# A change to a kernel

A Trainium2 kernel in raw Bass. Each change is traced through the code before it is run; then its result is given, and at the end why.

## The kernel

This version passes the check below. Lines that stand in the diff are not repeated here, as marked.

~~~python
from contextlib import ExitStack
import concourse.bass as bass
# ... lines 3 to 8 stand in the diff
AX_X = mybir.AxisListType.X
P = 128
EPS = 1e-5
def live(count):
    return not isinstance(count, int) or count > 0
def flamingo_gated_block(nc, x, ctx, g_xattn, g_ffn, Wq, Wk, Wv, Wskip, signs, scale, out):
    B, C, N = x.shape
    M = ctx.shape[2]
    PAIRS = B * C // P
    NT = N // P
    LAST = PAIRS - 1
    WARM_UP = 7
    assert 2 * C == P and M == P and N == 4 * P and PAIRS % 2 == 0 and PAIRS >= 8
    x_pairs = x.rearrange("(t b) c n -> (b c) t n", b=2)
    ctx_pairs = ctx.rearrange("(t b) c m -> (b c) t m", b=2)
    out_pairs = out.rearrange("(t b) c n -> (b c) t n", b=2)
    halves = [slice(0, C), slice(C, 2 * C)]
    with ExitStack() as stack:
        def sbuf(name, shape, dtype=F32):
            return stack.enter_context(nc.sbuf_tensor(name, shape, dtype))
        def bank(name, shape):
            return stack.enter_context(nc.psum_tensor(name, shape, F32))
        def sem(name):
            return stack.enter_context(nc.semaphore(name))
        ident = sbuf("ident", [P, P])
        minus_half = sbuf("minus_half", [P, 2])
        wq_sb = sbuf("wq_sb", [C, C])
        wk_sb = sbuf("wk_sb", [C, C])
        wskip_twice = sbuf("wskip_twice", [C, 2, C])
        wv_twice = sbuf("wv_twice", [C, 2, C])
        gates = sbuf("gates", [P, 4])
        tanh_gates = sbuf("tanh_gates", [P, 2])
# ... lines 41 to 54 stand in the diff
        probs = sbuf("probs", [P, 2, 2, NT, M])
        probs_t = sbuf("probs_t", [P, 2, 2, N])
        moments = sbuf("moments", [P, 2, 6])
        mean_var = sbuf("mean_var", [P, 2, 2])
        var_eps = sbuf("var_eps", [P, 2])
        minus_mean = sbuf("minus_mean", [P, 2])
        rstd = sbuf("rstd", [P, 2])
        shift = sbuf("shift", [P, 2])
        x1_normed = sbuf("x1_normed", [P, NT, P])
        turned_hi = sbuf("turned_hi", [P, NT, P], F16)
        turned_lo = sbuf("turned_lo", [P, NT, P], F16)
        ps_scores = [bank(f"ps_scores{b}", [P, NT, M]) for b in range(2)]
        ps_probs_t = [bank(f"ps_probs_t{b}", [P, N]) for b in range(2)]
        ps_attn = bank("ps_attn", [P, N])
        ps_turned = bank("ps_turned", [P, NT, P])
        ps_ffn = bank("ps_ffn", [P, N])
        ps_kv = bank("ps_kv", [P, 4, P])
        ps_late_ffn = [b[:, :, :].rearrange("p k m -> p (k m)") for b in (ps_scores[0], ps_scores[1], ps_kv)]
        ps_last_turned = ps_probs_t[0][:, :].rearrange("p (k m) -> p k m", k=NT)
        last_halves = [slice(0, N // 2), slice(N // 2, N)]
        setup_banks = [b[:, 0, :] for b in (ps_scores[0], ps_turned)] + [ps_probs_t[1][:, 0:C]]
        score_w_loaded = sem("score_w_loaded")
# ... lines 77 to 82 stand in the diff
        consts_set = sem("consts_set")
        ident_ready = sem("ident_ready")
        tanh_ready = sem("tanh_ready")
# ... lines 86 to 91 stand in the diff
        kv_made = sem("kv_made")
        attn_made = sem("attn_made")
# ... lines 94 to 101 stand in the diff
        lo_ready = sem("lo_ready")
        x_measured = sem("x_measured")
        x1_ready = sem("x1_ready")
        x1_measured = sem("x1_measured")
        out_ready = sem("out_ready")
        x1_normed_ready = sem("x1_normed_ready")
        scores_made = sem("scores_made")
        max_ready = sem("max_ready")
        exp_ready = sem("exp_ready")
        inv_ready = sem("inv_ready")
        probs_ready = sem("probs_ready")
        probs_turned = sem("probs_turned")
        aggregated = sem("aggregated")
        stats_ready = sem("stats_ready")
        rstd_made = sem("rstd_made")
        norm_ready = sem("norm_ready")
# ... lines 118 to 126 stand in the diff
            def load_x(t, par):
                if live(t - 1):
                    sp.wait_ge(x_measured, t - 1)
                sp.dma_start(x_all[:, t, :], x_pairs[:, t, :]).then_inc(x_loaded[par], 16)
            def load_ctx(t, par):
# ... lines 132 to 140 stand in the diff
            load_x(0, 0)
            sp.dma_start(wk_sb[:, :], Wk).then_inc(score_w_loaded, 16)
            sp.dma_start(wq_sb[:, :], Wq).then_inc(score_w_loaded, 16)
            load_ctx(0, 0)
            load_x(1, 1)
            twice = [C, 2, C]
            sp.dma_start(wv_twice[:, :, :], Wv[:, None, :].broadcast_to(twice)).then_inc(w_loaded, 16)
# ... lines 148 to 163 stand in the diff
                sp.dma_start(out_pairs[:, LAST, cols], x_all[:, LAST, cols]).then_inc(stored, 16)
# ... lines 165 to 205 stand in the diff
                turned, ready = ((turned_hi, hi_ready), (turned_lo, lo_ready))[part]
                pe.wait_ge(ready, t + 1)
                for k in range(NT):
                    mm = pe.matmul(sums_to[:, cols], turned[:, k, :], signs_sb[:, k, cols],
                                   start=part == 0 and k == 0, stop=part == 1 and k == NT - 1)
                mm.then_inc(made, 1)
            def ffn(t):
                if live(t):
                    pe.wait_ge(out_ready, t)
                ffn_part(t, 0, ps_ffn, head_used)
                ffn_part(t, 1, ps_ffn, ffn_made)
# ... lines 217 to 223 stand in the diff
                    mm = pe.transpose(ps_probs_t[b][:, j * P:(j + 1) * P], probs[:, par, b, j, :], ident[:, :])
                mm.then_inc(probs_turned, 1)
            def turn_x1(t, turned=ps_turned):
                pe.wait_ge(x1_normed_ready, t + 1)
                for k in range(NT):
                    mm = pe.transpose(turned[:, k, :], x1_normed[:, k, :], ident[:, :])
                mm.then_inc(x1_turned, 1)
            def step(t, par, peeled=True):
                now = not peeled or 0 <= t < PAIRS
                before = not peeled or 1 <= t <= PAIRS
                if now:
                    scores(t, 0, par)
                if before:
# ... lines 237 to 278 stand in the diff
            for t in range(3, 5):
                step(t, t % 2)
            with pe.Fori(5, PAIRS - 2, 2) as t:
                for odd in range(2):
                    step(t + odd, (1 + odd) % 2, peeled=False)
            scores(LAST, 0, 1)
            turn_probs(LAST - 1, 1, 0)
            scores(LAST, 1, 1)
            ffn(LAST - 3)
            values(LAST - 1, 0)
            turn_probs(LAST, 0, 1)
            turn_x1(LAST - 2)
            turn_probs(LAST, 1, 1)
            skip(LAST, 1)
            values(LAST, 1)
            pe.wait_ge(out_ready, LAST - 2)
            ffn_part(LAST - 2, 0, ps_ffn, head_used)
            pe.wait_ge(lo_ready, LAST - 1)
            turn_x1(LAST - 1)
            ffn_part(LAST - 2, 1, ps_ffn, ffn_made)
            ffn_part(LAST - 1, 0, ps_late_ffn[0], head_used)
            turn_x1(LAST, ps_last_turned)
            ffn_part(LAST - 1, 1, ps_late_ffn[0], ffn_made)
            for part, made in enumerate((head_used, ffn_made)):
                for sums_to, cols in zip(ps_late_ffn[1:], last_halves):
                    ffn_part(LAST, part, sums_to, made, cols)
        @block.scalar
        def _(act):
            def head(t, turned=ps_turned):
                act.wait_ge(x1_turned, t + 1)
                if live(t):
                    act.wait_ge(head_used, t)
                nc.scalar.activation(turned_hi[:, :, :], turned[:, :, :], ACT.Copy).then_inc(hi_ready, 1)
            def exponentials(t, b, par):
                act.wait_ge(max_ready, 2 * t + b + 1)
                for j in range(NT):
# ... lines 315 to 329 stand in the diff
                    act.wait_ge(attn_made, t - 1)
                nc.scalar.activation(probs_t[:, par, 0, :], ps_probs_t[0][:, :], ACT.Copy).then_inc(probs_t0_ready, 1)
            def step(t, par, peeled=True):
# ... lines 333 to 367 stand in the diff
            head(LAST - 2)
            head(LAST - 1)
            act.wait_ge(lo_ready, LAST)
            head(LAST, ps_last_turned)
        @block.vector
        def _(dve):
            def rest(t, turned=ps_turned):
                dve.wait_ge(hi_ready, t + 1)
                if live(t):
                    dve.wait_ge(ffn_made, t)
                nc.vector.tensor_tensor(turned_lo[:, :, :], turned[:, :, :], turned_hi[:, :, :],
                                        ALU.subtract).then_inc(lo_ready, 1)
            def maxima(t, b):
                dve.wait_ge(scores_made, 2 * t + b + 1)
                nc.vector.tensor_reduce(minus_max[:, b, :], ps_scores[b][:, :, :], AX_X, ALU.max,
                                        negate=True).then_inc(max_ready, 1)
            def measure_x(t, par):
                dve.wait_ge(x_loaded[par], 16 * (t // 2 + 1) if isinstance(t, int) else (t - par) * 8 + 16)
                nc.vector.bn_stats(moments[:, 0, :], x_all[:, t, :]).then_inc(x_measured, 1)
            def residual(t, par):
                if live(t - 1) and par < 2:
                    dve.wait_ge(out_ready, t - 1)
                dve.wait_ge(attn_made, t + 1)
                nc.vector.tensor_tensor(x1[:, par, :], ps_attn[:, :], x_all[:, t, :], ALU.add).then_inc(x1_ready, 1)
            def measure_x1(t, par):
                dve.wait_ge(x1_ready, t + 1)
                nc.vector.bn_stats(moments[:, 1, :], x1[:, par, :]).then_inc(x1_measured, 1)
# ... lines 395 to 415 stand in the diff
                dve.wait_ge(exp_ready, 2 * t + b + 1)
                nc.vector.reciprocal(inv_sums[:, b, :], sums[:, b, :]).then_inc(inv_ready, 1)
            def result(t, par, product=ps_ffn):
                dve.wait_ge(ffn_made, t + 1)
                nc.vector.scalar_tensor_tensor(out=x_all[:, t, :], in0=product[:, :], scalar=ffn_gain[:, 0:1],
                                               in1=x1[:, par, :], op0=ALU.mult, op1=ALU.add).then_inc(out_ready, 1)
            def copy_probs(t, par):
                dve.wait_ge(probs_turned, 2 * t + 2)
                if live(t - 1):
                    dve.wait_ge(attn_made, t - 1)
                nc.vector.tensor_copy(probs_t[:, par, 1, :], ps_probs_t[1][:, :]).then_inc(probs_t1_ready, 1)
            def step(t, par, peeled=True):
                now = not peeled or 0 <= t < PAIRS
                before = not peeled or 1 <= t <= PAIRS
                if now:
                    maxima(t, 0)
                if before:
                    copy_probs(t - 1, 1 - par)
# ... lines 434 to 441 stand in the diff
                    residual(t - 1, 1 - par)
                if now:
                    invert(t, 1)
                if before:
                    measure_x1(t - 1, 1 - par)
                if not peeled or 2 <= t <= PAIRS + 1:
                    rest(t - 2)
                if not peeled or t <= PAIRS:
                    statistics(t)
# ... lines 451 to 491 stand in the diff
            maxima(LAST, 1)
            invert(LAST, 0)
            result(LAST - 3, 0)
            invert(LAST, 1)
            residual(LAST - 1, 0)
            measure_x1(LAST - 1, 0)
            statistics(LAST)
            copy_probs(LAST, 1)
            rest(LAST - 2)
# ... lines 501 to 507 stand in the diff
            rest(LAST - 1)
            result(LAST - 2, 1)
            rest(LAST, ps_last_turned)
            result(LAST - 1, 0, ps_late_ffn[0])
            for k, cols in enumerate(last_halves):
                dve.wait_ge(ffn_made, LAST + 1 + k)
                nc.vector.scalar_tensor_tensor(out=x_all[:, LAST, cols], in0=ps_late_ffn[1 + k][:, cols],
                                               scalar=ffn_gain[:, 0:1], in1=x1[:, 2, cols], op0=ALU.mult,
                                               op1=ALU.add).then_inc(out_ready, 1)
        @block.gpsimd
# ... lines 518 to 533 stand in the diff
                nc.gpsimd.tensor_scalar(x1_normed[:, :, :].rearrange("p k n -> p (k n)"), x1[:, par, :],
                                        rstd[:, 1:2], shift[:, 1:2], ALU.mult, ALU.add).then_inc(x1_normed_ready, 1)
            def divide(t, b, par):
                pool.wait_ge(inv_ready, 2 * t + b + 1)
# ... lines 538 to 547 stand in the diff
                    normalize_x1(t - 1, 1 - par)
            nc.gpsimd.memset(ident[:, :], 0.0).then_inc(ident_ready, 1)
            pool.wait_ge(ident_ready, 1)
            nc.gpsimd.affine_select(out=ident[:, :], in_=ident[:, :], compare_op=ALU.not_equal, fill=1.0, base=0,
                                    pattern=[[-1, P]], channel_multiplier=1).then_inc(ident_ready, 1)
# ... lines 553 to 580 stand in the diff
def kernel(**inputs):
    import numpy as np
    import concourse.bacc as bacc
    from concourse.bass_utils import run_bass_kernel_spmd as run
    nc = bacc.Bacc("TRN2", target_bir_lowering=False, num_devices=1)
    arrays, args = {}, []
    for name in _INS:
        a = np.ascontiguousarray(inputs[name])
        arrays[f"in_{name}"] = a
        args.append(nc.dram_tensor(f"in_{name}", a.shape, mybir.dt.from_np(a.dtype), kind="ExternalInput").ap())
    shape = inputs["x"].shape
    args.append(nc.dram_tensor("out", shape, F32, kind="ExternalOutput").ap())
    flamingo_gated_block(nc, *args)
    return run(nc, [arrays], core_ids=[0]).results[0]["out"]
~~~

## The check

Each version is built for the chip and then run in the instruction-level simulator with its race detector on. The run must end, and the outputs must be finite and agree with the reference within bounds. A version can fail by a data race, a semaphore race, a deadlock, NaN or inf, wrong values, a read of memory that it has not written, or a refusal by the build. The simulator fills memory that was never written with NaN and refuses most reads of bytes that still belong to an earlier tile.

## Change 1, to the kernel above

~~~diff
--- before.py
+++ after.py
@@ -3,6 +3,7 @@
 from concourse import mybir
 F32 = mybir.dt.float32
 F16 = mybir.dt.float16
+BF16 = mybir.dt.bfloat16
 U8 = mybir.dt.uint8
 ALU = mybir.AluOpType
 ACT = mybir.ActivationFunctionType
@@ -41,14 +42,21 @@
         ffn_gain = sbuf("ffn_gain", [P, 1])
         signs_raw = sbuf("signs_raw", [P, NT, N], U8)
         signs_sb = sbuf("signs_sb", [P, NT, N], F16)
-        score_w = sbuf("score_w", [P, P])
-        skip_w = sbuf("skip_w", [P, P])
+        score_w = sbuf("score_w", [P, 2, P])
         value_w = sbuf("value_w", [P, P])
+        skip_w = sbuf("skip_w", [P, C])
+        skip_rest = sbuf("skip_rest", [P, 2, C])
+        skip_parts = sbuf("skip_parts", [P, 3, C], BF16)
         x_all = sbuf("x_all", [P, PAIRS, N])
         ctx_in = sbuf("ctx_in", [P, 2, M])
-        keys_values = sbuf("keys_values", [P, 2, 2, P])
+        first_keys = sbuf("first_keys", [P, 2, M])
+        key_parts = sbuf("key_parts", [P, 2, 3, 2, M], BF16)
+        values_sb = sbuf("values_sb", [P, 2, P])
         up = sbuf("up", [P, 2, N])
+        up_parts = sbuf("up_parts", [P, 2, 2, N], F16)
+        stacks = sbuf("stacks", [P, 2, 2, N], F16)
         x1 = sbuf("x1", [P, 3, N])
+        key_rest = sbuf("key_rest", [P, 2, M])
         minus_max = sbuf("minus_max", [P, 2, NT])
         sums = sbuf("sums", [P, 2, NT])
         inv_sums = sbuf("inv_sums", [P, 2, NT])
@@ -77,6 +85,7 @@
         w_loaded = sem("w_loaded")
         gates_loaded = sem("gates_loaded")
         signs_loaded = sem("signs_loaded")
+        stacks_loaded = [sem(f"stacks_loaded{k}") for k in range(2)]
         x_loaded = [sem(f"x_loaded{k}") for k in range(2)]
         ctx_loaded = [sem(f"ctx_loaded{k}") for k in range(2)]
         stored = sem("stored")
@@ -86,6 +95,7 @@
         gain_ready = sem("gain_ready")
         w_products = sem("w_products")
         w_ready = sem("w_ready")
+        skip_split = sem("skip_split")
         first_keys_made = sem("first_keys_made")
         first_keys_ready = sem("first_keys_ready")
         signs_ready = sem("signs_ready")
@@ -94,8 +104,15 @@
         head_used = sem("head_used")
         ffn_made = sem("ffn_made")
         x1_turned = sem("x1_turned")
-        kv_ready = sem("kv_ready")
+        values_ready = sem("values_ready")
+        stacks_free = sem("stacks_free")
         up_ready = sem("up_ready")
+        up_hi_ready = sem("up_hi_ready")
+        up_lo_ready = sem("up_lo_ready")
+        keys_hi_ready = sem("keys_hi_ready")
+        key_rest_made = sem("key_rest_made")
+        keys_mid_ready = sem("keys_mid_ready")
+        keys_lo_ready = sem("keys_lo_ready")
         hi_ready = sem("hi_ready")
         probs_t0_ready = sem("probs_t0_ready")
         probs_t1_ready = sem("probs_t1_ready")
@@ -118,9 +135,11 @@
         moments_seen = sem("moments_seen")
         norm_seen = sem("norm_seen")
         block = stack.enter_context(nc.Block())
+        def stacks_count(t, par):
+            return 64 * (t // 2 + 1) if isinstance(t, int) else (t - par) * 32 + 64
         def norms_in(t):
             if isinstance(t, int):
-                return slice(0 if t + 2 < PAIRS else 1, 2 if t >= 1 else 1)
+                return slice(0 if t + 3 < PAIRS else 1, 2 if t >= 1 else 1)
             return slice(0, 2)
         @block.sync
         def _(sp):
@@ -132,9 +151,14 @@
                 if live(t - 1):
                     sp.wait_ge(kv_made, t - 1)
                 sp.dma_start(ctx_in[:, par, :], ctx_pairs[:, t, :]).then_inc(ctx_loaded[par], 16)
-            def load(t, par):
-                load_x(t, par)
-                load_ctx(t, par)
+            def stack(t, par):
+                done = t + 1
+                sp.wait_ge(stacks_free, done)
+                sp.wait_ge(up_lo_ready, done)
+                for part in range(2):
+                    for b in range(2):
+                        sp.dma_start(stacks[halves[part], par, b, :],
+                                     up_parts[halves[b], par, part, :]).then_inc(stacks_loaded[par], 16)
             def store(t):
                 sp.wait_ge(out_ready, t + 1)
                 sp.dma_start(out_pairs[:, t, :], x_all[:, t, :]).then_inc(stored, 16)
@@ -148,16 +172,29 @@
             sp.dma_start(wskip_twice[:, :, :], Wskip[:, None, :].broadcast_to(twice)).then_inc(w_loaded, 16)
             load_ctx(1, 1)
             sp.dma_start(signs_raw[:, :, :], signs.rearrange("(k p) f -> p k f", p=P)).then_inc(signs_loaded, 16)
-            LAG = 7
-            for t in range(2, LAG):
-                load(t, t % 2)
-            with sp.Fori(LAG, PAIRS - 2, 2) as t:
+            load_x(2, 0)
+            load_x(3, 1)
+            stack(0, 0)
+            load_ctx(2, 0)
+            load_x(4, 0)
+            stack(1, 1)
+            def step(t, par, peeled=True):
+                if not peeled or t + 2 < PAIRS:
+                    stack(t + 2, par)
+                if not peeled or t + 5 < PAIRS:
+                    load_x(t + 5, 1 - par)
+                if not peeled or t + 3 < PAIRS:
+                    load_ctx(t + 3, 1 - par)
+                if not peeled or t >= 4:
+                    store(t - 4)
+            for t in range(0, 4):
+                step(t, t % 2)
+            with sp.Fori(4, PAIRS - 6, 2) as t:
                 for odd in range(2):
-                    load(t + odd, (LAG + odd) % 2)
-                    store(t + odd - LAG)
-            for t in range(PAIRS - 1, PAIRS):
-                load(t, t % 2)
-            for t in range(LAST - LAG, LAST):
+                    step(t + odd, odd, peeled=False)
+            for t in range(PAIRS - 6, PAIRS - 2):
+                step(t, t % 2)
+            for t in range(LAST - 5, LAST):
                 store(t)
             for k, cols in enumerate(last_halves):
                 sp.wait_ge(out_ready, LAST + 1 + k)
@@ -165,41 +202,56 @@
             sp.wait_ge(stored, 16 * (PAIRS + 1))
         @block.tensor
         def _(pe):
+            def keys(par):
+                for b in range(2):
+                    mm = pe.matmul(ps_kv[:, b, :], score_w[:, b, :], ctx_in[:, par, :], start=True, stop=True)
+                return mm
+            def values_of_ctx(par):
+                pe.matmul(ps_kv[:, 2, :], ctx_in[:, par, :], value_w[:, :], start=True, stop=True).then_inc(kv_made, 1)
             def kv(t, par):
                 pe.wait_ge(ctx_loaded[par], 16 * (t // 2 + 1) if isinstance(t, int) else (t - par) * 8 + 16)
-                if live(t):
-                    pe.wait_ge(kv_ready, t)
-                pe.matmul(ps_kv[:, 0, :], score_w[:, :], ctx_in[:, par, :], start=True, stop=True)
-                pe.matmul(ps_kv[:, 1, :], ctx_in[:, par, :], value_w[:, :], start=True, stop=True).then_inc(kv_made, 1)
-            def first_keys():
+                if isinstance(t, int) and t == 2:
+                    pe.wait_ge(first_keys_ready, 2)
+                else:
+                    pe.wait_ge(values_ready, t)
+                keys(par)
+                values_of_ctx(par)
+            def keys_of_pair_0():
                 pe.wait_ge(ctx_loaded[0], 16)
                 pe.wait_ge(w_ready, 1)
-                pe.matmul(ps_kv[:, 0, :], score_w[:, :], ctx_in[:, 0, :], start=True, stop=True).then_inc(first_keys_made, 1)
-            def first_values():
-                pe.wait_ge(w_ready, 3)
-                pe.matmul(ps_kv[:, 1, :], ctx_in[:, 0, :], value_w[:, :], start=True, stop=True).then_inc(kv_made, 1)
+                keys(0).then_inc(first_keys_made, 1)
+            def values_of_pair_0():
+                pe.wait_ge(w_ready, 2)
+                values_of_ctx(0)
             def keep_warm(count):
                 for _ in range(count):
                     pe.matmul(ps_ffn[:, 0:P], ident[:, :], ident[:, :], start=True, stop=True)
             def scores(t, b, par):
                 if b == 0:
+                    pe.wait_ge(stacks_loaded[par], stacks_count(t, par))
+                    pe.wait_ge(keys_lo_ready, t - 1)
+                pe.wait_ge(exp_ready, 2 * t + b - 1)
+                for j in range(NT):
+                    for part in range(3):
+                        mm = pe.matmul(ps_scores[b][:, j, :], stacks[:, par, b, j * P:(j + 1) * P],
+                                       key_parts[:, par, part, b, :], start=part == 0, stop=part == 2)
+                mm.then_inc(scores_made, 1)
+            def first_scores(t, b, par):
+                if b == 0:
                     pe.wait_ge(up_ready, t + 1)
-                    if live(t):
-                        pe.wait_ge(kv_ready, t + 1)
-                    else:
-                        pe.wait_ge(first_keys_ready, 1)
+                    pe.wait_ge(first_keys_ready, t + 1)
                 if live(2 * t + b - 1):
                     pe.wait_ge(exp_ready, 2 * t + b - 1)
                 half = halves[b]
                 for j in range(NT):
                     mm = pe.matmul(ps_scores[b][:, j, :], up[half, par, j * P:(j + 1) * P],
-                                   keys_values[half, par, 0, :], start=True, stop=True)
+                                   first_keys[half, par, :], start=True, stop=True)
                 mm.then_inc(scores_made, 1)
             def values(t, par):
                 pe.wait_ge(probs_t0_ready, t + 1)
                 pe.wait_ge(probs_t1_ready, t + 1)
                 for b, half in enumerate(halves):
-                    mm = pe.matmul(ps_attn[half, :], keys_values[:, par, 1, half], probs_t[:, par, b, :],
+                    mm = pe.matmul(ps_attn[half, :], values_sb[:, par, half], probs_t[:, par, b, :],
                                    start=False, stop=True, skip_group_check=True)
                 mm.then_inc(attn_made, 1)
             def ffn_part(t, part, sums_to, made, cols=slice(0, N)):
@@ -217,7 +269,11 @@
             def skip(t, par):
                 if live(t):
                     pe.wait_ge(x1_ready, t)
-                pe.matmul(ps_attn[:, :], skip_w[:, :], up[:, par, :], start=True, stop=False, skip_group_check=True)
+                for part in range(3):
+                    for b, half in enumerate(halves):
+                        mm = pe.matmul(ps_attn[half, :], skip_parts[:, part, :], stacks[:, par, b, :],
+                                       start=part == 0, stop=False, skip_group_check=True)
+                mm.then_inc(stacks_free, 1)
             def turn_probs(t, b, par):
                 pe.wait_ge(probs_ready, 2 * t + b + 1)
                 for j in range(NT):
@@ -237,42 +293,46 @@
                     turn_probs(t - 1, 1, 1 - par)
                 if now:
                     scores(t, 1, par)
+                if not peeled or t + 1 < PAIRS:
+                    kv(t + 1, 1 - par)
                 if not peeled or t >= 3:
                     ffn(t - 3)
                 if before:
                     values(t - 1, 1 - par)
                 if not peeled or 2 <= t <= PAIRS + 1:
                     turn_x1(t - 2)
-                if not peeled or t + 1 < PAIRS:
-                    kv(t + 1, 1 - par)
                 if now:
                     turn_probs(t, 0, par)
                     skip(t, par)
+            pe.sem_inc(stacks_free, 2)
             pe.wait_ge(ident_ready, 2)
             keep_warm(WARM_UP)
             pe.wait_ge(score_w_loaded, 32)
             for b, half in enumerate(halves):
-                mm = pe.matmul(setup_banks[0][half, half], wk_sb[:, :], wq_sb[:, :], start=True, stop=True)
+                mm = pe.matmul(setup_banks[0][half, 0:C], wk_sb[:, :], wq_sb[:, :], start=True, stop=True)
             mm.then_inc(w_products, 1)
             keep_warm(2)
-            first_keys()
-            scores(0, 0, 0)
+            keys_of_pair_0()
+            first_scores(0, 0, 0)
             pe.wait_ge(w_loaded, 32)
             for k, w in ((1, wv_twice), (2, wskip_twice)):
                 pe.transpose(setup_banks[k][:, 0:C], w[:, :, :].rearrange("o b c -> o (b c)"),
                              ident[0:C, 0:C]).then_inc(w_products, 1)
-            scores(0, 1, 0)
-            first_values()
+            first_scores(0, 1, 0)
+            values_of_pair_0()
+            kv(1, 1)
+            keep_warm(2)
+            pe.wait_ge(skip_split, 6)
+            pe.wait_ge(stacks_loaded[0], stacks_count(0, 0))
             skip(0, 0)
-            kv(1, 1)
-            keep_warm(4)
-            scores(1, 0, 1)
+            first_scores(1, 0, 1)
             turn_probs(0, 0, 0)
-            scores(1, 1, 1)
+            first_scores(1, 1, 1)
             turn_probs(0, 1, 0)
             kv(2, 0)
             values(0, 0)
             turn_probs(1, 0, 1)
+            pe.wait_ge(stacks_loaded[1], stacks_count(1, 1))
             skip(1, 1)
             step(2, 0)
             pe.wait_ge(signs_ready, 1)
@@ -315,15 +375,28 @@
                     last = nc.scalar.activation(probs[:, par, b, j, :], ps_scores[b][:, j, :], ACT.Exp,
                                                 bias=minus_max[:, b, j:j + 1], accum_out=sums[:, b, j:j + 1])
                 last.then_inc(exp_ready, 1)
-            def copy_kv(t, par):
+            def copy_keys(t, par):
                 act.wait_ge(kv_made, t + 1)
-                if live(t - 1):
-                    act.wait_ge(attn_made, t - 1)
-                nc.scalar.activation(keys_values[:, par, :, :], ps_kv[:, 0:2, :], ACT.Copy).then_inc(kv_ready, 1)
+                nc.scalar.activation(key_parts[:, par, 0, :, :], ps_kv[:, 0:2, :], ACT.Copy).then_inc(keys_hi_ready, 1)
+            def copy_values(t, par):
+                act.wait_ge(key_rest_made, t - 1)
+                act.wait_ge(attn_made, t - 1)
+                nc.scalar.activation(values_sb[:, par, :], ps_kv[:, 2, :], ACT.Copy).then_inc(values_ready, 1)
+            def copy_first_keys(par):
+                for b, half in enumerate(halves):
+                    last = nc.scalar.activation(first_keys[half, par, :], ps_kv[half, b, :], ACT.Copy)
+                last.then_inc(first_keys_ready, 1)
             def normalize(t, par):
                 act.wait_ge(norm_ready, t + 1)
+                if live(t - 1):
+                    act.wait_ge(up_lo_ready, t - 1)
                 nc.scalar.activation(up[:, par, :], x_all[:, t, :], ACT.Identity, bias=shift[:, 0:1],
                                      scale=rstd[:, 0:1]).then_inc(up_ready, 1)
+            def split_up(t, par):
+                act.wait_ge(up_ready, t + 1)
+                if live(t - 1):
+                    act.wait_ge(stacks_loaded[par], stacks_count(t, par) - 64)
+                nc.scalar.activation(up_parts[:, par, 0, :], up[:, par, :], ACT.Copy).then_inc(up_hi_ready, 1)
             def copy_probs(t, par):
                 act.wait_ge(probs_turned, 2 * t + 1)
                 if live(t - 1):
@@ -333,35 +406,51 @@
                 now = not peeled or 0 <= t < PAIRS
                 if now:
                     exponentials(t, 0, par)
+                if not peeled or t + 1 < PAIRS:
+                    copy_keys(t + 1, 1 - par)
+                if now:
                     exponentials(t, 1, par)
-                if not peeled or t + 1 < PAIRS:
-                    normalize(t + 1, 1 - par)
-                    copy_kv(t + 1, 1 - par)
+                if not peeled or t + 2 < PAIRS:
+                    normalize(t + 2, par)
+                    split_up(t + 2, par)
                 if not peeled or 2 <= t <= PAIRS + 1:
                     head(t - 2)
+                if not peeled or t + 1 < PAIRS:
+                    copy_values(t + 1, 1 - par)
                 if now:
                     copy_probs(t, par)
             normalize(0, 0)
             act.wait_ge(first_keys_made, 1)
-            nc.scalar.activation(keys_values[:, 0, 0, :], ps_kv[:, 0, :], ACT.Copy).then_inc(first_keys_ready, 1)
+            copy_first_keys(0)
+            split_up(0, 0)
             act.wait_ge(gates_loaded, 48)
             nc.scalar.activation(tanh_gates[:, :], gates[:, 0:2], ACT.Tanh).then_inc(tanh_ready, 1)
             normalize(1, 1)
             exponentials(0, 0, 0)
             act.wait_ge(kv_made, 1)
-            nc.scalar.activation(keys_values[:, 0, 1, :], ps_kv[:, 1, :], ACT.Copy).then_inc(kv_ready, 1)
-            copy_kv(1, 1)
+            nc.scalar.activation(values_sb[:, 0, :], ps_kv[:, 2, :], ACT.Copy).then_inc(values_ready, 1)
+            split_up(1, 1)
+            act.wait_ge(kv_made, 2)
+            nc.scalar.activation(values_sb[:, 1, :], ps_kv[:, 2, :], ACT.Copy).then_inc(values_ready, 1)
+            copy_first_keys(1)
             exponentials(0, 1, 0)
             normalize(2, 0)
+            split_up(2, 0)
             copy_probs(0, 0)
             exponentials(1, 0, 1)
+            act.wait_ge(scores_made, 4)
+            normalize(3, 1)
+            split_up(3, 1)
             exponentials(1, 1, 1)
-            copy_kv(2, 0)
+            copy_keys(2, 0)
+            copy_values(2, 0)
             copy_probs(1, 1)
             step(2, 0)
-            with act.Fori(3, PAIRS - 2, 2) as t:
+            with act.Fori(3, PAIRS - 4, 2) as t:
                 for odd in range(2):
                     step(t + odd, (1 + odd) % 2, peeled=False)
+            for t in range(PAIRS - 3, LAST):
+                step(t, t % 2)
             exponentials(LAST, 0, 1)
             exponentials(LAST, 1, 1)
             copy_probs(LAST, 1)
@@ -395,21 +484,29 @@
             def statistics(t):
                 cols = norms_in(t)
                 if cols.start == 0:
-                    dve.wait_ge(x_measured, t + 3)
+                    dve.wait_ge(x_measured, t + 4)
                 if cols.stop == 2:
                     dve.wait_ge(x1_measured, t)
-                if live(t + 2):
-                    dve.wait_ge(norm_ready, t + 2)
+                if live(t + 3):
+                    dve.wait_ge(norm_ready, t + 3)
                 dve.sem_inc(moments_seen, 1)
                 if cols.start == 0:
                     last = nc.vector.bn_aggr(mean_var[:, 0, :], moments[:, 0, :])
                 if cols.stop == 2:
                     last = nc.vector.bn_aggr(mean_var[:, 1, :], moments[:, 1, :])
                 last.then_inc(aggregated, 1)
-                dve.wait_ge(aggregated, t + 3)
+                dve.wait_ge(aggregated, t + 4)
                 nc.vector.tensor_scalar(minus_mean[:, cols], mean_var[:, cols, 0], -1.0, None, ALU.mult)
                 nc.vector.tensor_scalar(var_eps[:, cols], mean_var[:, cols, 1], EPS, None,
                                         ALU.add).then_inc(stats_ready, 1)
+            def split_keys(t, par):
+                dve.wait_ge(keys_hi_ready, t - 1)
+                if live(t - 2):
+                    dve.wait_ge(keys_lo_ready, t - 2)
+                nc.vector.tensor_tensor(key_rest[:, :, :], ps_kv[:, 0:2, :], key_parts[:, par, 0, :, :],
+                                        ALU.subtract).then_inc(key_rest_made, 1)
+                dve.wait_ge(key_rest_made, t - 1)
+                nc.vector.tensor_copy(key_parts[:, par, 1, :, :], key_rest[:, :, :]).then_inc(keys_mid_ready, 1)
             def invert(t, b):
                 if live(2 * t + b - 1):
                     dve.wait_ge(probs_ready, 2 * t + b - 1)
@@ -434,8 +531,10 @@
                 if now:
                     maxima(t, 1)
                     invert(t, 0)
-                if not peeled or t + 2 < PAIRS:
-                    measure_x(t + 2, par)
+                if not peeled or t + 1 < PAIRS:
+                    split_keys(t + 1, 1 - par)
+                if not peeled or t + 3 < PAIRS:
+                    measure_x(t + 3, 1 - par)
                 if not peeled or t >= 3:
                     result(t - 3, 1 - par)
                 if before:
@@ -451,41 +550,63 @@
             def block_diagonal(w, k):
                 dve.wait_ge(w_products, k + 1)
                 for half in halves:
-                    last = nc.vector.tensor_scalar(w[half, half], setup_banks[k][half, half if k == 0 else slice(0, C)],
-                                                   tanh_gates[half, 0:1] if k else float(C) ** -0.5, None, ALU.mult)
+                    last = nc.vector.tensor_scalar(w[half, half], setup_banks[k][half, 0:C], tanh_gates[half, 0:1],
+                                                   None, ALU.mult)
                 last.then_inc(w_ready, 1)
+            def split_skip_weights():
+                dve.wait_ge(w_products, 3)
+                nc.vector.tensor_scalar(skip_w[:, :], setup_banks[2][:, 0:C], tanh_gates[:, 0:1], None,
+                                        ALU.mult).then_inc(skip_split, 1)
+                remains = [skip_w[:, :], skip_rest[:, 0, :], skip_rest[:, 1, :]]
+                for part in range(3):
+                    dve.wait_ge(skip_split, 2 * part + 1)
+                    nc.vector.tensor_copy(skip_parts[:, part, :], remains[part]).then_inc(skip_split, 1)
+                    if part < 2:
+                        dve.wait_ge(skip_split, 2 * part + 2)
+                        nc.vector.tensor_tensor(remains[part + 1], remains[part], skip_parts[:, part, :],
+                                                ALU.subtract).then_inc(skip_split, 1)
             nc.vector.memset(minus_half[:, :], -0.5).then_inc(consts_set, 1)
-            for w in (score_w, skip_w, value_w):
-                nc.vector.memset(w[:, :], 0.0).then_inc(consts_set, 1)
-            step(-2, 0)
-            dve.wait_ge(consts_set, 4)
-            block_diagonal(score_w, 0)
-            step(-1, 1)
+            nc.vector.memset(score_w[:, :, :], 0.0).then_inc(consts_set, 1)
+            nc.vector.memset(value_w[:, :], 0.0).then_inc(consts_set, 1)
+            measure_x(0, 0)
+            statistics(-3)
+            dve.wait_ge(w_products, 1)
+            dve.wait_ge(consts_set, 3)
+            for b, half in enumerate(halves):
+                last = nc.vector.tensor_scalar(score_w[half, b, :].rearrange("c (two k) -> c two k", two=2),
+                                               setup_banks[0][half, None, 0:C].broadcast_to([C, 2, C]),
+                                               float(C) ** -0.5, None, ALU.mult)
+            last.then_inc(w_ready, 1)
+            measure_x(1, 1)
+            statistics(-2)
             dve.wait_ge(tanh_ready, 1)
             nc.vector.tensor_tensor(ffn_gain[:, :], tanh_gates[:, 1:2], gates[:, 2:3], ALU.mult).then_inc(gain_ready, 1)
             maxima(0, 0)
             block_diagonal(value_w, 1)
-            block_diagonal(skip_w, 2)
+            maxima(0, 1)
+            split_skip_weights()
             dve.wait_ge(gain_ready, 1)
-            maxima(0, 1)
             measure_x(2, 0)
-            statistics(0)
+            statistics(-1)
             invert(0, 0)
             invert(0, 1)
+            measure_x(3, 1)
+            statistics(0)
             maxima(1, 0)
             maxima(1, 1)
             copy_probs(0, 0)
             invert(1, 0)
-            measure_x(3, 1)
+            measure_x(4, 0)
             residual(0, 0)
             invert(1, 1)
             measure_x1(0, 0)
+            split_keys(2, 0)
             statistics(1)
             step(2, 0)
-            with dve.Fori(3, PAIRS - 4, 2) as t:
+            with dve.Fori(3, PAIRS - 6, 2) as t:
                 for odd in range(2):
                     step(t + odd, (1 + odd) % 2, peeled=False)
-            for t in range(PAIRS - 3, LAST):
+            for t in range(PAIRS - 5, LAST):
                 step(t, t % 2)
             maxima(LAST, 0)
             copy_probs(LAST - 1, 0)
@@ -501,7 +622,7 @@
             residual(LAST, 2)
             measure_x1(LAST, 2)
             statistics(LAST + 1)
-            dve.wait_ge(norm_ready, LAST + 4)
+            dve.wait_ge(norm_ready, LAST + 5)
             dve.wait_ge(x1_turned, LAST)
             nc.vector.tensor_scalar(x1_normed[:, :, :].rearrange("p k n -> p (k n)"), x1[:, 2, :], rstd[:, 1:2],
                                     shift[:, 1:2], ALU.mult, ALU.add).then_inc(x1_normed_ready, 1)
@@ -518,16 +639,18 @@
         def _(pool):
             def norm_factors(t):
                 cols = norms_in(t)
-                pool.wait_ge(stats_ready, t + 3)
-                if live(t + 2) and (not isinstance(t, int) or t + 1 < PAIRS):
-                    pool.wait_ge(up_ready, t + 2)
+                pool.wait_ge(stats_ready, t + 4)
+                if live(t + 3) and (not isinstance(t, int) or t + 2 < PAIRS):
+                    pool.wait_ge(up_ready, t + 3)
+                if live(t - 1):
+                    pool.wait_ge(x1_normed_ready, t - 1)
                 nc.gpsimd.tensor_tensor(rstd[:, cols], var_eps[:, cols], minus_half[:, cols],
                                         ALU.pow).then_inc(rstd_made, 1)
-                pool.wait_ge(rstd_made, t + 3)
+                pool.wait_ge(rstd_made, t + 4)
                 nc.gpsimd.tensor_tensor(shift[:, cols], minus_mean[:, cols], rstd[:, cols],
                                         ALU.mult).then_inc(norm_ready, 1)
             def normalize_x1(t, par):
-                pool.wait_ge(norm_ready, t + 4)
+                pool.wait_ge(norm_ready, t + 5)
                 if live(t):
                     pool.wait_ge(x1_turned, t)
                 pool.sem_inc(norm_seen, 1)
@@ -538,10 +661,23 @@
                 nc.gpsimd.tensor_tensor(probs[:, par, b, :, :], probs[:, par, b, :, :],
                                         inv_sums[:, b, :, None].broadcast_to([P, NT, M]),
                                         ALU.mult).then_inc(probs_ready, 1)
+            def split_up(t, par):
+                pool.wait_ge(up_hi_ready, t + 1)
+                nc.gpsimd.tensor_tensor(up_parts[:, par, 1, :], up[:, par, :], up_parts[:, par, 0, :],
+                                        ALU.subtract).then_inc(up_lo_ready, 1)
+            def split_keys(t, par):
+                pool.wait_ge(keys_mid_ready, t - 1)
+                nc.gpsimd.tensor_tensor(key_parts[:, par, 2, :, :], key_rest[:, :, :], key_parts[:, par, 1, :, :],
+                                        ALU.subtract).then_inc(keys_lo_ready, 1)
             def step(t, par, peeled=True):
                 if not peeled or 0 <= t < PAIRS:
                     divide(t, 0, par)
+                if not peeled or t + 1 < PAIRS:
+                    split_keys(t + 1, 1 - par)
+                if not peeled or 0 <= t < PAIRS:
                     divide(t, 1, par)
+                if not peeled or t + 2 < PAIRS:
+                    split_up(t + 2, par)
                 if not peeled or t <= PAIRS:
                     norm_factors(t)
                 if not peeled or 1 <= t <= PAIRS:
@@ -553,28 +689,35 @@
             for k, scalar in enumerate((g_xattn, g_ffn, scale)):
                 pool.dma_start(gates[:, k:k + 1], scalar[None, :].broadcast_to([P, 1])).then_inc(gates_loaded, 16)
             pool.wait_ge(consts_set, 1)
-            step(-2, 0)
-            step(-1, 1)
+            norm_factors(-3)
+            norm_factors(-2)
+            split_up(0, 0)
+            norm_factors(-1)
+            split_up(1, 1)
+            divide(0, 0, 0)
+            divide(0, 1, 0)
+            norm_factors(0)
+            split_up(2, 0)
             pool.wait_ge(signs_loaded, 16)
             for k in range(NT):
                 last = nc.gpsimd.tensor_scalar(signs_sb[:, k, :], signs_raw[:, k, :], 2.0, -1.0, ALU.mult, ALU.add)
             last.then_inc(signs_ready, 1)
-            norm_factors(0)
-            divide(0, 0, 0)
-            divide(0, 1, 0)
-            step(1, 1)
+            divide(1, 0, 1)
+            divide(1, 1, 1)
+            split_up(3, 1)
+            split_keys(2, 0)
+            norm_factors(1)
+            normalize_x1(0, 0)
             step(2, 0)
-            with pool.Fori(3, PAIRS - 4, 2) as t:
+            with pool.Fori(3, PAIRS - 6, 2) as t:
                 for odd in range(2):
                     step(t + odd, (1 + odd) % 2, peeled=False)
-            for t in range(PAIRS - 3, LAST):
+            for t in range(PAIRS - 5, LAST):
                 step(t, t % 2)
             divide(LAST, 0, 1)
             divide(LAST, 1, 1)
-            pool.wait_ge(x1_normed_ready, LAST - 1)
             norm_factors(LAST)
             normalize_x1(LAST - 1, 0)
-            pool.wait_ge(x1_normed_ready, LAST)
             norm_factors(LAST + 1)
 _INS = ["x", "ctx_1024", "g_xattn", "g_ffn", "L0_xattn_Wq", "L0_xattn_Wk", "L0_xattn_Wv", "L0_xattn_Wskip",
         "L0_ffn_kernel", "L0_ffn_scale"]
~~~

### Trace

1. Hunks, in order.
   - BF16 is added.
   - score_w becomes [P,2,P]. skip_w becomes [P,C]. New buffers: skip_rest, skip_parts, first_keys, key_parts, values_sb, up_parts, stacks, key_rest.
   - New semaphores cover stacks, key splits, up splits and skip_split.
   - norms_in moves from lag 2 to lag 3.
   - SP gains `stack` and a new loop.
   - PE gains two-block keys, three-part scores and skip, and an earlier kv.
   - ACT gains copy_keys, copy_values and split_up.
   - DVE gains split_keys and split_skip_weights, and its statistics are shifted.
   - Pool gains split_up and split_keys.
   - Loop bounds change on SP, ACT, DVE and Pool.

2. Algebra of the scores. score_w[half, b, :] is filled as [C,2,C] with the same product twice, and the rest is zeroed (`consts_set, 3` matches three memsets). Keys of block b therefore appear in both 64-row halves. stacks[halves[part], par, b] takes up_parts[halves[b], par, part], so rows 0–63 are hi and 64–127 lo. The 128-row contraction gives (hi+lo)·key, and three bf16 parts rebuild the key. fp16 hi plus lo holds about 22 bits. The skip uses the same stacking with skip_w duplicated over both halves by the transpose of wskip_twice. Values hold.

3. PSUM flags. In scores each column block runs start, middle, stop before the next block begins. Could the next `start` destroy the previous block? It clears bits, not data, and that block is finished. In skip the two halves interleave; rows 0–63 and 64–127 are different quadrants, and the Trainium skill's PSUM page makes the zero region a bank × written quadrants. Each half accumulates separately, and values(t) adds later.

4. skip_split by hand: product 1; copy waits 1, gives 2; subtract waits 2, gives 3; copy 4; subtract 5; copy 6. PE waits 6 before skip(0), so its weights are written. This also covers the DVE read of ps_probs_t[1] before turn_probs(0,1) writes it.

5. ps_kv at start. keys_of_pair_0 waits w_ready 1; ACT copies the halves after first_keys_made 1. values_of_pair_0 writes the same bank: is ACT still reading? first_scores(0,0) has already waited first_keys_ready 1. kv(1) waits values_ready 1. kv(2) waits `first_keys_ready, 2`, and copy_first_keys(1) is the later of the two ACT copies for pair 1. No collision there.

6. ps_kv in steady state, pair t≥2. ACT hi copy gives keys_hi t-1; DVE waits t-1 and gives key_rest_made t-1; ACT copy_values waits that; kv(t+1) waits values_ready t+1. The three readers and the next writer are serial. For pair 2: 1, 1, then values_ready 3, and kv(3) waits 3.

7. Reuse of key buffers. key_rest is single: DVE waits keys_lo_ready t-2 for t>2, so Pool has read the previous one. key_parts[par] was read by scores(t-2); copy_keys(t) follows kv_made t+1, which PE issues after those scores, and PE matmuls complete in order. scores(t) waits keys_lo t-1, whose chain includes mid and hi. values_sb[par] waits attn_made t-1, meaning values(t-2) finished.

8. Does values(LAST) have its operand, and may ffn_part(LAST) overwrite ps_kv, when no kv follows to wait values_ready PAIRS? copy_values(LAST) sits in ACT step LAST-1, before copy_probs(LAST). values(LAST) waits probs_t0_ready LAST+1. ScalarE is strict FIFO in the Trainium skill's TensorE page, and exponentials already signals four activations from its last one. That carries both accesses.

9. up and up_parts. normalize(t) waits up_lo_ready t-1, so Pool has read pair t-2. First scores also read up: normalize(2) follows exponentials(0,1), which implies scores(0,1); normalize(3) has `act.wait_ge(scores_made, 4)`. split_up(t) waits stacks_loaded count minus 64: for t=2, 64 on index 0, pair 0's four DMAs. A register t with par 1, t=5, gives 4·32+64=192, equal to 64·3.

10. stacks. PE adds 2 to stacks_free; stack(0) needs 1, stack(1) 2, stack(2) 3, which is skip(0). Could another pair's DMA satisfy a stacks_loaded wait early? stack(t+2) needs stacks_free t+3, that is skip(t) after PE's wait on pair t; and up_lo t+3 follows ACT's own wait. The four completions are counted in full.

11. Statistics. Stage s has count s+4: -3 gives 1. normalize(0) waits norm_ready 1. statistics(-1) waits x_measured 3, after measure_x(2). norm_factors(t) waits up_ready t+3, so normalize(t+2) has read column 0, and x1_normed_ready t-1 protects column 1. normalize_x1(0) waits 5, made by norm_factors(1). At the end norm_factors(LAST+1) reaches LAST+5, which DVE waits for.

12. Startup hang test. SP: load_x(2), load_x(3) need x_measured 1 and 2; DVE measures pairs 0 and 1 before any stack. stack(0) needs up_lo 1: Pool after norm_factors(-2), ACT after first keys. PE at skip(0) needs only that and skip_split. ACT split_up(2) needs 64 on stacks_loaded[0]; Pool divide(0,0) does not wait for split_up(2). stack(1) needs up_lo 2, before divide(0,0) on Pool, with up_hi 2 after kv_made 1. DVE measure_x(4) needs load_x(4), placed before stack(1) on SP and waiting x_measured 3. copy_keys(2) needs kv(2), which precedes values(0). All advance.

13. Middle trip t=8. ACT copy_keys(9) waits kv_made 10. PE kv(9) comes after scores(8,1), which needs exp_ready 16, the previous pair's. kv(9) needs values_ready 9 from ACT step 7. DVE split_keys(9) precedes result(5), so copy_values(9) follows. SP step 6 issues stack(8) after skip(6), load_x(11) after x_measured 10 from DVE step 7. No cycle.

14. Loop ends, PAIRS even. DVE and Pool: 3..PAIRS-6, then PAIRS-5..LAST-1. ACT: 3..PAIRS-4, then PAIRS-3, PAIRS-2. SP: 0–3, 4..PAIRS-7, then PAIRS-6..PAIRS-3; stores end at LAST-6 and resume at LAST-5. With PAIRS equal to 8 SP's Python ranges would both hold steps 2 and 3. The batch size is not printed, so that stays only a possibility; 12 or more is exact.

15. Operands. Matmuls pair F16 with BF16, neither fp32; the Trainium skill does not say how a builder treats that mix. DVE subtracts take one PSUM input at most; Pool touches SBUF only. New buffers add under 20 KiB per partition; the total depends on PAIRS.

16. Weighing. The riskiest new access is the reuse of ps_kv by three readers, closed by `act.wait_ge(key_rest_made, t - 1)` and `pe.wait_ge(values_ready, t)`. Remaining doubts are the unprinted PAIRS and the mixed 16-bit types. The forecast is that the version will pass.

Verdict before the run: it passes the check (chance of passing: 77 in 100).

### Result

The version passed the check.

## Why change 1 passed

A near version failed with a data race:

~~~text
PsumBankConflict: PSUM bank conflict (core 0): PE WRITE(ps_kv) and the earlier PE WRITE(ps_kv) both use PSUM bank 7, partitions 0-31, and nothing orders them: the earlier instruction is PE instruction #12 and engine PE is only synchronized with PE instructions through #9. PSUM collision: two Tensor Engine matmuls from different row tiles (stationary operands at SBUF partitions 0 and 64, tiling mode 64x128) write the same PSUM bank quadrant (partitions 0-127 and 0-127) without ordering. The PE array runs different row tiles of one tiling mode concurrently; on trn2 this is NRT error 1004 (PSUM_COLLISION) at 4 or more fp32 columns per matmul and silently wrong sums at 1-2 columns.
[cut]
~~~

From that version to this one (the hunks that bear on the fault; 9 others are left out):

~~~diff
--- before.py
+++ after.py
@@ -43,9 +43,9 @@
         signs_raw = sbuf("signs_raw", [P, NT, N], U8)
         signs_sb = sbuf("signs_sb", [P, NT, N], F16)
-        score_w = sbuf("score_w", [P, P])
+        score_w = sbuf("score_w", [P, 2, P])
+        value_w = sbuf("value_w", [P, P])
         skip_w = sbuf("skip_w", [P, C])
         skip_rest = sbuf("skip_rest", [P, 2, C])
         skip_parts = sbuf("skip_parts", [P, 3, C], BF16)
-        value_w = sbuf("value_w", [P, P])
         x_all = sbuf("x_all", [P, PAIRS, N])
         ctx_in = sbuf("ctx_in", [P, 2, M])
@@ -204,6 +204,6 @@
         def _(pe):
             def keys(par):
-                for b, half in enumerate(halves):
-                    mm = pe.matmul(ps_kv[:, b, :], score_w[half, :], ctx_in[half, par, :], start=True, stop=True)
+                for b in range(2):
+                    mm = pe.matmul(ps_kv[:, b, :], score_w[:, b, :], ctx_in[:, par, :], start=True, stop=True)
                 return mm
             def values_of_ctx(par):
@@ -561,10 +567,14 @@
                                                 ALU.subtract).then_inc(skip_split, 1)
             nc.vector.memset(minus_half[:, :], -0.5).then_inc(consts_set, 1)
+            nc.vector.memset(score_w[:, :, :], 0.0).then_inc(consts_set, 1)
             nc.vector.memset(value_w[:, :], 0.0).then_inc(consts_set, 1)
             measure_x(0, 0)
             statistics(-3)
             dve.wait_ge(w_products, 1)
-            for half in halves:
-                last = nc.vector.tensor_scalar(score_w[:, half], setup_banks[0][:, 0:C], float(C) ** -0.5, None, ALU.mult)
+            dve.wait_ge(consts_set, 3)
+            for b, half in enumerate(halves):
+                last = nc.vector.tensor_scalar(score_w[half, b, :].rearrange("c (two k) -> c two k", two=2),
+                                               setup_banks[0][half, None, 0:C].broadcast_to([C, 2, C]),
+                                               float(C) ** -0.5, None, ALU.mult)
             last.then_inc(w_ready, 1)
             measure_x(1, 1)
~~~

The place most easily broken is the pair of key products in `keys`, which both write `ps_kv`. That tensor is [P, 4, P] in fp32, 4 × 128 × 4 = 2048 bytes per partition, so blocks 0 and 1 share one bank.

The near version issued `score_w[half, :], ctx_in[half, par, :]`: 64-row operands starting at partitions 0 and 64. Its message names exactly that: stationary operands at partitions 0 and 64, mode 64x128, one `ps_kv` bank. The pair is likely the two iterations of `keys`; no instruction is named in source form.

The rule comes from the message and the Trainium skill's PSUM page: different row tiles must not access one bank at once, and issue order on TensorE does not separate them.

This version issues `score_w[:, b, :], ctx_in[:, par, :]`, 128 rows each, so both products use one row tile. `memset(score_w[:, :, :], 0.0)`, ordered by `dve.wait_ge(consts_set, 3)`, zeroes the other half and keeps the other batch element out of the sum.

The 64-row products that remain in `first_scores` go to `ps_scores[b]`, a different bank per half. In `skip` the halves differ by column tile, which that page allows.

The trace in hindsight. The forecast was right, but the trace never asked the row-tile question. Step 2 states the fact that answers it, the zero-padded score_w, only as algebra. Step 3 treats accumulation bits and quadrants; step 16 names the readers of ps_kv as riskiest, and that ordering does hold.

Step 13 is false at "x_measured 10 from DVE step 7": step t runs `measure_x(t + 3, 1 - par)`, so step 6 measures pair 9 and brings the count to 10; step 7 brings 11. Its conclusion stands.

Step 14 left PAIRS open because the batch size is not printed; step 15 left the F16 with BF16 matmuls open. The pass settles both for this build and simulator; a chip run of this version is not run.

To carry over. When a change splits a matmul's contraction into halves that start at different partitions, check that products from different row tiles of one tiling mode do not land in one PSUM bank quadrant without a wait or an explicit drain between them; order of issue on TensorE does not order them.
